# A change to a kernel

A Trainium2 kernel in raw Bass. Each change is traced through the code before it is run; then its result is given, and at the end why.

## The inputs

From the reference program:

~~~python
kernel_name = 'mk_adaln_d1_jaxref_r8_c0910b'
_drawn_inputs = setup_inputs
def setup_inputs(seed: int=0):
    np.random.seed(seed)
    _w = jnp.asarray
    def _L0_attn_setup():
        import jax, jax.numpy as jnp
        import numpy as np
        NUM_HEADS = 16
        BASE = 10000.0
        def _rope(t, cos_t, sin_t):
            k_max = t.shape[-1] // 2
            tr = t.reshape(*t.shape[:-1], k_max, 2)
            x0, x1 = (tr[..., 0], tr[..., 1])
            out = jnp.stack([cos_t * x0 - sin_t * x1, sin_t * x0 + cos_t * x1], axis=-1)
            return out.reshape(t.shape)
        key = jax.random.key(seed)
        ks = jax.random.split(key, 5)
        b, n, c = (4, 512, 128)
        return {'x': jax.random.normal(ks[0], (b, n, c), jnp.float32), 'W_qk': jax.random.normal(ks[1], (2 * c, c), jnp.float32) * 0.02, 'b_qk': jax.random.normal(ks[2], (2 * c,), jnp.float32) * 0.02, 'lepe_w': jax.random.normal(ks[3], (c, 1, 3), jnp.float32) * 0.1, 'lepe_b': jax.random.normal(ks[4], (c,), jnp.float32) * 0.02}
    _L0_attn_in = _L0_attn_setup()
    def _L0_ffn_setup():
        import jax, jax.numpy as jnp
        import numpy as np
        B, N, DIM = (2, 256, 128)
        HEADS, DIM_HEAD, EXPERTS = (8, 64, 8)
        SCALE = DIM_HEAD ** (-0.5)
        key = jax.random.key(seed)
        ks = jax.random.split(key, 6)
        dim_inner = HEADS * DIM_HEAD
        return {'x': jax.random.normal(ks[0], (B, N, DIM), jnp.float32), 'w_q': jax.random.normal(ks[1], (DIM, dim_inner), jnp.float32) * 0.02, 'w_k': jax.random.normal(ks[2], (DIM, dim_inner), jnp.float32) * 0.02, 'w_gate': jax.random.normal(ks[3], (DIM, HEADS * EXPERTS), jnp.float32) * 0.02, 'value_experts': jax.random.normal(ks[4], (EXPERTS, HEADS, DIM, DIM_HEAD), jnp.float32) * 0.02, 'output_experts': jax.random.normal(ks[5], (EXPERTS, HEADS, DIM_HEAD, DIM), jnp.float32) * 0.02}
    _L0_ffn_in = _L0_ffn_setup()
    _L0_c = _w((lambda *s: np.random.randn(*s).astype(np.float32) * 0.05)(4, 128))
    _L0_wmod = _w((lambda *s: np.random.randn(*s).astype(np.float32) * 0.05)(128, 6 * 128) * 128 ** (-0.5))
    _d = {'L0_attn_x': _L0_attn_in['x'], 'L0_attn_W_qk': _L0_attn_in['W_qk'], 'L0_attn_b_qk': _L0_attn_in['b_qk'], 'L0_attn_lepe_w': _L0_attn_in['lepe_w'], 'L0_attn_lepe_b': _L0_attn_in['lepe_b'], 'L0_ffn_w_q': _L0_ffn_in['w_q'], 'L0_ffn_w_k': _L0_ffn_in['w_k'], 'L0_ffn_w_gate': _L0_ffn_in['w_gate'], 'L0_ffn_value_experts': _L0_ffn_in['value_experts'], 'L0_ffn_output_experts': _L0_ffn_in['output_experts'], 'L0_c': _L0_c, 'L0_wmod': _L0_wmod}
    _x0 = _d['L0_attn_x']
    _d['L0_attn_x'] = jax.random.normal(jax.random.fold_in(jax.random.key(seed), 1), (4, 1024, 128), dtype=_x0.dtype)
    del _x0
    return _d
def setup_inputs(seed=0):
    import zlib
    import numpy as np
    out = dict(_drawn_inputs(seed))
    spreads = {}
    factors = {'L0_attn_W_qk': 8.0,
     'L0_attn_b_qk': 24.395,
     'L0_attn_lepe_b': 8.0,
     'L0_ffn_w_q': 8.0,
     'L0_ffn_w_k': 8.0,
     'L0_ffn_w_gate': 8.0,
     'L0_ffn_value_experts': 8.0,
     'L0_ffn_output_experts': 8.0}
    for name, (base, spread) in spreads.items():
        noise = np.random.default_rng([zlib.crc32(name.encode()), seed]).standard_normal(out[name].shape)
        drawn = base * np.exp(spread * noise) if base else spread * noise
        out[name] = jnp.asarray(drawn.astype(out[name].dtype))
    for name, factor in factors.items():
        out[name] = (out[name] * factor).astype(out[name].dtype)
    return out
~~~

## The kernel

This version passes the check below. Parts that the changes do not touch are left out, as marked.

~~~python
from contextlib import ExitStack
import numpy as np
import concourse.bass as bass
from concourse import mybir
B, N, C = 4, 1024, 128
T = N // 128
LH = 16
LD = C // LH
H, K, E = 8, 64, 8
HP = H // 2
EC = E * K // 128
SCALE = float(K) ** -0.5
EPS = 1e-5
MASKED = -1e30
SATURATED = 17.0
MOD_SA, MOD_CA, MOD_GA, MOD_SB, MOD_CB, MOD_GB = range(6)
CONSTS = {"ident": C, "rot": C, "rot_t": C, "same_head": C, "head_of": LH, "rank": E, "expert_of": EC,
          "causal": 128, "causal_t": 128, "row_of": H * 128}
KEPT = 7
CONST_AT = {n: sum(list(CONSTS.values())[:i]) for i, n in enumerate(CONSTS)}
MAX_ORDER = [4, 0, 5, 1, 6, 2, 7, 3]
KEY_ORDER = [0, 4, 1, 5, 2, 6, 3, 7]
HEAD_ORDER = [(what, n) for what, ns in (
    ("max", (0, 1)), ("values", (0, 1)), ("score", (0,)), ("values", (2,)), ("score", (1,)),
    ("max", (2, 3)), ("score", (2,)), ("values", (3,)), ("score", (3,)),
    ("max", (4, 5)), ("values", (4,)), ("score", (4, 5)),
    ("max", (6, 7)), ("values", (5,)), ("score", (6, 7)), ("row", (0,)), ("values", (6, 7)),
) for n in ns]
PROJECTED = [2, 3, 5, 7, 8, 8, 8, 8, 8]
VALUES_MAX = [(t, e) for t in (5, 6) for e in (1, 3, 5, 7)]
P_AT = [128 * (T * j - j * (j - 1) // 2) for j in range(T + 1)]
SMALL_LOADS = 10
DVE_STEPS = 48
def adaln_block(nc, x, w_qk_t, b_q, b_k, lepe_w, lepe_b, w_q, w_k, w_gate, v_exp, o_exp, c_t, w_mod, consts, out):
    f32, bf16, u32, f32r = mybir.dt.float32, mybir.dt.bfloat16, mybir.dt.uint32, mybir.dt.float32r
    ALU, ACT, AX = mybir.AluOpType, mybir.ActivationFunctionType, mybir.AxisListType
    ctx = ExitStack()
    with ctx:
        def sb(name, shape, dt=f32):
            return ctx.enter_context(nc.sbuf_tensor(name, shape, dt))
        per_batch = {}
        def sem(name, per=0):
            made = ctx.enter_context(nc.semaphore(name))
            per_batch[id(made)] = per
            return made
        def own(h):
            return slice(K * (h % 2), K * (h % 2) + K)
        def other(h):
            return own(h + 1)
        def tiles(ap, w=C):
            return ap.rearrange("p (t c) -> p t c", c=w)
        small_loaded = sem("small_loaded")
# ... lines 53 to 64 left out
        hT_ready = sem("hT_ready", 1)
        h2T_ready = sem("h2T_ready", 1)
        hn_ps = sem("hn_ps", 1)
        hn_ready = sem("hn_ready", 1)
        q_ps = sem("q_ps", 1)
        k_ps = sem("k_ps", 1)
        qmin_ready = sem("qmin_ready", 1)
        kmin_ready = sem("kmin_ready", 1)
        qexp_ready = sem("qexp_ready", 1)
        kexp_ready = sem("kexp_ready", 1)
        qT_ready = sem("qT_ready", 1)
        k_ready = sem("k_ready", 1)
        conv_mid = sem("conv_mid", 1)
        conv_ready = sem("conv_ready", 1)
# ... lines 79 to 104 left out
        max_ready = sem("max_ready", T * H)
        maxrow_ps = sem("maxrow_ps", H)
        maxrow_ready = sem("maxrow_ready", H)
        maxrow_in = sem("maxrow_in", 16 * H)
# ... lines 109 to 134 left out
        def const(name, rows=128):
            at, tensor = CONST_AT[name], cst
            if at >= kept:
                at, tensor = at - kept, cst_once
            return tensor[0:rows, at:at + CONSTS[name]]
        ident = const("ident")
        wqk_sb = sb("wqk_sb", [C, 2 * C])
        bq_sb, bk_sb = sb("bq_sb", [C, 1]), sb("bk_sb", [1, C])
        bq1_sb = sb("bq1_sb", [C, 1])
        lw_sb, lb_sb = sb("lw_sb", [C, 3]), sb("lb_sb", [C, 1])
        wq_sb, wk_sb = sb("wq_sb", [C, H * K]), sb("wk_sb", [C, H * K])
        wg_sb = sb("wg_sb", [C, H * E])
        v_w = sb("v_w", [C, E, H * K])
        o_w = sb("o_w", [128, H * EC, C])
        cT_sb, sig_sb, silu_sb = sb("cT_sb", [C, B]), sb("sig_sb", [C, B]), sb("silu_sb", [C, B])
# ... lines 150 to 163 left out
        conv, ke, qe, qT, kn = (spare[:, i * N:(i + 1) * N] for i in range(3, 8))
# ... lines 165 to 171 left out
        hn = v_flat[:, 0:T * (C + 1)].rearrange("p (t c) -> p t c", c=C + 1)
# ... lines 173 to 181 left out
        def wmod_view(m):
            return wmod_sb[:, m * C:(m + 1) * C]
# ... lines 184 to 189 left out
        m8, mrow = sb("m8", [128, 2, T]), sb("mrow", [T, 2, 128], f32r)
        rden = sb("rden", [128, 2, 4])
        PS = ctx.enter_context(nc.psum_tensor("PS", [128, 8 * 512], f32))
        def bank(i, n=1):
            return PS[:, i * 512:(i + n) * 512]
        def max_slot(h, t):
            return bank(4 if h == 0 else 1, 2) if t >= 4 else bank(6 if h == 0 else 0)
        block = ctx.enter_context(nc.Block())
        class Counts:
            def __init__(self, eng, first=0):
                self.eng, self.held, self.start = eng, None, {}
                self.ahead = 0
                self.target = eng.alloc_register(f"{eng.engine.name}_target")
                for per in sorted({p for p in per_batch.values() if p}):
                    self.start[per] = eng.alloc_register(f"{eng.engine.name}_start_{per}")
                    eng.reg_mov(self.start[per], first * per)
# ... lines 206 to 213 left out
            def next_batch(self):
                self.held = None
                for per, register in self.start.items():
                    self.eng.reg_add(register, register, per)
# ... lines 218 to 252 left out
            def deviations():
                for k in range(2):
                    pool.wait_ge(var_ready, upto(var_ready, k + 1))
                    nc.gpsimd.tensor_tensor(rstd[:], ve[:], half_sb[:], ALU.pow).then_inc(rstd_ready, 1)
# ... lines 257 to 265 left out
            def keep_x1():
                pool.wait_ge(x1_ready, upto(x1_ready, 1))
                pool.sem_inc(wait_carried, 1)
                nc.gpsimd.tensor_copy(x1_sb[:], x1_next).then_inc(x1_kept, 1)
# ... lines 270 to 297 left out
        def _(act):
            act.wait_ge(small_loaded, 16 * SMALL_LOADS)
            nc.scalar.activation(sig_sb[:], cT_sb[:], ACT.Exp, scale=-1.0).then_inc(silu_exp_ready, 1)
            act.wait_ge(setup_ready, 1)
            upto = Counts(act)
            def modulated():
                act.wait_ge(xnT_ps, upto(xnT_ps, 1))
                act.wait_ge(mod_picked, upto(mod_picked, 1))
                nc.scalar.activation(hT[:, 1:N + 1], bank(0, 2), ACT.Identity,
                                                      scale=modb[:, MOD_CA:MOD_CA + 1],
                                                      bias=modb[:, MOD_SA:MOD_SA + 1]).then_inc(hT_ready, 1)
                act.wait_ge(hT_ready, upto(hT_ready, 1))
                nc.scalar.activation(conv[:], hT[:, 1:N + 1], ACT.Identity,
                                                      scale=lw_sb[:, 1:2], bias=lb_sb[:]).then_inc(conv_mid, 1)
            def exp_keys():
                act.wait_ge(kmin_ready, upto(kmin_ready, 1))
                nc.scalar.activation(ke, ke, ACT.Exp).then_inc(kexp_ready, 1)
            def exp_queries():
                act.wait_ge(qmin_ready, upto(qmin_ready, 1))
                nc.scalar.activation(qe, qe, ACT.Exp).then_inc(qexp_ready, 1)
            def modulated_2():
                act.wait_ge(xnT_ps, upto(xnT_ps, 2))
                nc.scalar.activation(h2T[:], bank(6, 2), ACT.Identity,
                                                       scale=modb[:, MOD_CB:MOD_CB + 1],
                                                       bias=modb[:, MOD_SB:MOD_SB + 1]).then_inc(h2T_ready, 1)
            def double(h):
                act.wait_ge(oT_ps, upto(oT_ps, h // 2 + 1))
                if h >= 4:
                    act.wait_ge(z_ready, upto(z_ready, EC * (h - 3)))
                src = bank(2, 2)[K * (h % 2):K * (h % 2 + 1)]
                nc.scalar.activation(oT[0:K, h % 4, :], src, ACT.Copy)
                nc.scalar.activation(oT[K:2 * K, h % 4, :], src, ACT.Copy).then_inc(oT_ready, 1)
            def batch(last):
                def upper_parts(h, step):
                    q, k = qk[own(h), 0, h // 2, :], qk[own(h), 1, h // 2, :]
                    if step == 0:
                        if h >= 3:
                            act.wait_ge(score_ps, upto(score_ps, T * (h - 2)))
                        nc.scalar.activation(q_hl[own(h), h % 3, :], q, ACT.Copy).then_inc(q_hi_ready, 1)
                    elif step == 1:
                        nc.scalar.activation(k_hh[own(h), h % 3, :], k, ACT.Copy).then_inc(k_hi_ready, 1)
                    else:
                        nc.scalar.activation(k_hh[other(h), h % 3, :], k, ACT.Copy).then_inc(k_hh_ready, 1)
                def projected(t):
                    act.wait_ge(proj_ps, upto(proj_ps, t + 1))
                    nc.scalar.activation(qk[:, t % 2, t // 2, :], bank(4 + 2 * (t % 2), 2),
                                         ACT.Copy).then_inc(proj_ready, 1)
                projected(0)
                projected(1)
                act.wait_ge(top_ready, upto(top_ready, 1))
                nc.scalar.activation(gate[:], top[:], ACT.Exp, scale=-1.0).then_inc(topexp_ready, 1)
                act.wait_ge(out_stored, upto(out_stored, 0))
                for t in range(T):
                    act.wait_ge(val_ps, upto(val_ps, E * t + 1))
                    nc.scalar.activation(v_sb[:, t, :, 0:K], tiles(bank(E * t % 4), K), ACT.Copy).then_inc(val_first, 1)
                    for n in range(*PROJECTED[t:t + 2]):
                        projected(n)
                    if t == 1:
                        act.wait_ge(proj_ready, upto(proj_ready, 2))
                    if t in (1, 2):
                        for step in range(3):
                            upper_parts(t - 1, step)
                act.wait_ge(proj_ready, upto(proj_ready, 2 * HP))
                act.wait_ge(x1_kept, upto(x1_kept, 1))
                for h in range(H):
                    if h >= 2:
                        act.wait_ge(av_ps, upto(av_ps, 2 * (h - 1)))
                    for n, j in enumerate(KEY_ORDER):
                        act.wait_ge(score_ps, upto(score_ps, T * h + n + 1))
                        src = bank(3, 2)[:, 128 * j:N] if j < 4 else bank(5)[:, 128 * (j - 4):512]
                        nc.scalar.activation(p_sb[:, h % 2, P_AT[j]:P_AT[j + 1]], src, ACT.Exp,
                                             scale=SCALE).then_inc(prob_ready, 1)
                        if n in (1, 3, 5) and h + 2 < H:
                            upper_parts(h + 2, n // 2)
                        if h == H - 1 and n == 1:
                            act.wait_ge(selT_ps, upto(selT_ps, 1))
                            nc.scalar.activation(selT[:], bank(0, 2)[0:H], ACT.Copy).then_inc(selT_ready, 1)
                for what in (double, 0), (double, 1), modulated, (double, 2), (double, 3), exp_keys, exp_queries, \
                        (double, 4), (double, 5), (double, 6), (double, 7), modulated_2:
                    if isinstance(what, tuple):
                        what[0](what[1])
                    elif not last:
                        upto.ahead = 1
                        what()
                        upto.ahead = 0
                act.wait_ge(z_used, upto(z_used, H * EC))
                act.wait_ge(gb_ready, upto(gb_ready, 1))
                nc.scalar.activation(yT, bank(0, 2), ACT.Copy, scale=gb_sb[:]).then_inc(yT_ready, 1)
                upto.next_batch()
            modulated()
            exp_keys()
            exp_queries()
            modulated_2()
            with act.Fori(0, B - 1):
                batch(False)
            batch(True)
        @block.vector
        def _(dve):
# ... lines 396 to 399 left out
            def link0(ins):
                steps[0] += 1
                ins.then_inc(dve_step, 1)
                dve.wait_ge(dve_step, steps[0])
# ... lines 404 to 413 left out
            dve.wait_ge(small_loaded, 16 * SMALL_LOADS)
            v.tensor_copy(ident_b[:], ident)
            v.tensor_copy(causal_b[:], const("causal"))
            v.tensor_copy(causal_tb[:], const("causal_t"))
            v.tensor_copy(row_of_b[:], const("row_of", H))
            v.tensor_scalar(bq1_sb[:], bq_sb[:], 1.0, None, ALU.add)
            dve.wait_ge(silu_exp_ready, 1)
            link0(v.tensor_scalar(sig_sb[:], sig_sb[:], 1.0, None, ALU.add))
            link0(v.reciprocal(sig_sb[:], sig_sb[:]))
            v.tensor_tensor(silu_sb[:], sig_sb[:], cT_sb[:], ALU.mult).then_inc(silu_ready, 1)
            dve.wait_ge(mod_ps_ready, 1)
            link0(v.tensor_copy(mod_sb[:].rearrange("p m b -> p (m b)"), bank(0)[:, 0:6 * B]))
            for m in (MOD_CA, MOD_CB):
# ... lines 427 to 441 left out
            def link(ins):
                links[0] += 1
                ins.then_inc(dve_step, 1)
                dve.wait_ge(dve_step, upto(dve_step, base + links[0] - upto.ahead * DVE_STEPS))
            def variances(src):
                for t in range(T):
                    last = v.bn_stats(stats[:, t, :], src[:, t, :])
                link(last)
                dve.sem_inc(wait_carried, 1)
                for t in range(T):
                    last = v.bn_aggr(mv[:, t, :], stats[:, t, :])
                link(last)
                v.tensor_scalar(ve[:], mv[:, :, 1], EPS, None, ALU.add).then_inc(var_ready, 1)
            def normalised(src, k):
                dve.wait_ge(rstd_ready, upto(rstd_ready, k + 1))
                for t in range(T):
                    v.tensor_scalar(xn[:, t, :], src[:, t, :], mv[:, t, 0:1], rstd[:, t:t + 1],
                                                     ALU.subtract, ALU.mult).then_inc(xn_ready, 1)
            def first_norm(nb):
                link(v.tensor_copy(modb[:], mod_sb[:, :, bass.ds(nb, 1)].rearrange("p m b -> p (m b)")))
                dve.sem_inc(mod_picked, 1)
                dve.wait_ge(x_loaded, upto(x_loaded, 16))
                variances(x_sb)
            def first_norm_2():
                normalised(x_sb, 0)
            def h_natural():
                dve.wait_ge(hn_ps, upto(hn_ps, 1))
                v.tensor_copy(hn[:, :, 0:C], tiles(bank(6, 2)))
                v.memset(hn[:, :, C:C + 1], 1.0).then_inc(hn_ready, 1)
            def keys_min():
                dve.wait_ge(k_ps, upto(k_ps, 1))
                v.tensor_scalar(ke, bank(6, 2), 0.0, None, ALU.min).then_inc(kmin_ready, 1)
            def queries_min():
                dve.wait_ge(q_ps, upto(q_ps, 1))
                v.tensor_scalar(qe, bank(6, 2), bq_sb[:], 0.0, ALU.add, ALU.min).then_inc(qmin_ready, 1)
            def keys():
                dve.wait_ge(kexp_ready, upto(kexp_ready, 1))
                v.scalar_tensor_tensor(kn, bank(6, 2), 1.0, ke, ALU.add, ALU.max).then_inc(k_ready, 1)
            def queries():
                dve.wait_ge(qexp_ready, upto(qexp_ready, 1))
                v.scalar_tensor_tensor(qT, bank(6, 2), bq1_sb[:], qe, ALU.add, ALU.max).then_inc(qT_ready, 1)
            def keys_values():
                dve.wait_ge(kv_ps, upto(kv_ps, 1))
                v.tensor_tensor(kv_sb[:], bank(6)[:, 0:C], const("same_head"), ALU.mult).then_inc(kv_ready, 1)
                link(v.tensor_copy(ksum[:], bank(6)[:, C:C + 1]))
                v.tensor_scalar(kvz[:, C:C + LH], const("head_of"), ksum[:], None, ALU.mult).then_inc(kmean_ready, 1)
            def rotated():
                dve.wait_ge(rkv_ps, upto(rkv_ps, 1))
                v.tensor_copy(rkv_sb[:], bank(7)[:, 0:C]).then_inc(rkv_ready, 1)
            def rotated_back():
                dve.wait_ge(rrkv_ps, upto(rrkv_ps, 1))
                v.tensor_copy(kvz[:, 0:C], bank(6)[:, 0:C]).then_inc(rrkv_ready, 1)
                dve.wait_ge(den_ps, upto(den_ps, 1))
                v.tensor_scalar(den[:], bank(7)[:, 0:T * LH], 1e-6, None, ALU.add).then_inc(den_ready, 1)
                dve.wait_ge(den_ready, upto(den_ready, 1))
                link(v.reciprocal(den[:], den[:]))
            def convolved():
                dve.wait_ge(conv_mid, upto(conv_mid, 1))
                link(v.scalar_tensor_tensor(conv[:], hT[:, 0:N], lw_sb[:, 0:1], conv[:], ALU.mult, ALU.add))
                v.scalar_tensor_tensor(conv[:], hT[:, 2:N + 2], lw_sb[:, 2:3], conv[:],
                                                          ALU.mult, ALU.add).then_inc(conv_ready, 1)
            def attended():
                dve.wait_ge(att_ps, upto(att_ps, 1))
                att_h = att[:].rearrange("p t (h d) -> p (t h) d", d=LD)
                v.tensor_tensor(att_h, tiles(bank(6, 2), LD), den[:].unsqueeze(2).broadcast_to([128, T * LH, LD]),
                                ALU.mult).then_inc(att_ready, 1)
            def residual():
                dve.wait_ge(conv_ps, upto(conv_ps, 1))
                link(v.tensor_tensor(att[:], att[:], tiles(bank(6, 2)), ALU.add))
            def residual_2(nb):
                link(v.tensor_tensor(att[:], att[:], ga_row[:, bass.ds(nb, 1), :].broadcast_to([128, T, C]), ALU.mult))
            def residual_3():
                v.tensor_tensor(x1_next[:], att[:], x_sb[:], ALU.add).then_inc(x1_ready, 1)
            def residual_stats():
                dve.wait_ge(x1_ready, upto(x1_ready, 1))
                variances(x1_next)
            def second_norm():
                normalised(x1_next, 1)
            def batch(b, last):
# ... lines 521 to 531 left out
                v.reciprocal(gate[:], gate[:]).then_inc(gate_ready, 1)
                def maxima(h, ns):
                    for n in ns:
                        t = MAX_ORDER[n]
                        dve.wait_ge(max_ps, upto(max_ps, T * h + n + 1))
                        v.tensor_reduce(m8[:, h % 2, t:t + 1], max_slot(h, t)[:, 0:128 * (t + 1)], AX.X, ALU.max).then_inc(max_ready, 1)
                def max_row(h):
                    dve.wait_ge(maxrow_ps, upto(maxrow_ps, h + 1))
                    if h >= 2:
                        dve.wait_ge(maxrow_in, upto(maxrow_in, 16 * (h - 1)))
                    v.tensor_scalar(mrow[:, h % 2, :], max_slot(h, 0)[0:T, 0:128], -1.0, None,
                                                         ALU.mult).then_inc(maxrow_ready, 1)
                def lower_queries(h):
                    dve.wait_ge(q_hi_ready, upto(q_hi_ready, h + 1))
                    v.tensor_tensor(q_hl[other(h), h % 3, :], qk[own(h), 0, h // 2, :],
                                    q_hl[own(h), h % 3, :].bitcast(f32), ALU.subtract).then_inc(q_lo_ready, 1)
                def upper_queries(h):
                    if h >= 2:
                        dve.wait_ge(score_ps, upto(score_ps, T * (h - 1)))
                    v.tensor_copy(q_hm[own(h), h % 2, :], q_hl[own(h), h % 3, :].bitcast(f32)).then_inc(q_hm_ready, 1)
                for t in range(T):
                    dve.wait_ge(val_first, upto(val_first, t + 1))
                    for e in range(1, E):
                        dve.wait_ge(val_ps, upto(val_ps, E * t + e + 1))
                        dve.sem_inc(wait_carried, 1)
                        pick = mask[:, t * H:(t + 1) * H, e:e + 1].bitcast(u32).broadcast_to([128, H, K])
                        v.copy_predicated(v_sb[:, t, :, 0:K], pick, tiles(bank((E * t + e) % 4), K)).then_inc(val_picked, 1)
                        if (t, e) in VALUES_MAX:
                            maxima(0, (VALUES_MAX.index((t, e)),))
                        if (t, e) == (T - 1, 4):
                            max_row(0)
                        dve.wait_ge(val_picked, upto(val_picked, (E - 1) * t + e))
                    if t == 3:
                        lower_queries(0)
                        upper_queries(0)
                    if t == 4:
                        lower_queries(1)
                v.memset(v_sb[:, :, :, K:K + 1], 1.0).then_inc(mask_ready, 1)
                def heads_out(h, half):
                    dve.wait_ge(av_ps, upto(av_ps, 2 * h + half + 1))
                    src = bank(6 + half)[:, 0:4 * (K + 1)].rearrange("p (t k) -> p t k", k=K + 1)
                    link(v.reciprocal(rden[:, half, :], src[:, :, K]))
                    g = gate[:].rearrange("p (t h) -> p t h", h=H)[:, 4 * half:4 * half + 4, h]
                    link(v.tensor_tensor(rden[:, half, :], rden[:, half, :], g, ALU.mult))
                    v.tensor_tensor(o_sb[:, 4 * half:4 * half + 4, h, :], src[:, :, 0:K],
                                                    rden[:, half, :].unsqueeze(2).broadcast_to([128, 4, K]), ALU.mult).then_inc(o_ready, 1)
                for h in range(H):
                    if h + 1 < H:
                        maxima(h + 1, range(4))
                        upper_queries(h + 1)
                        maxima(h + 1, (4, 5))
                    if h == H - 1:
                        v.tensor_copy(gb_sb[:], modb[:, MOD_GB:MOD_GB + 1]).then_inc(gb_ready, 1)
                        dve.wait_ge(gb_ready, upto(gb_ready, 1))
                        if not last:
                            upto.ahead = 1
                            first_norm(b + 1)
                            upto.ahead = 0
                    if h >= 1:
                        heads_out(h - 1, 0)
                    if h + 1 < H:
                        maxima(h + 1, (6, 7))
                        max_row(h + 1)
                    if h + 2 < H:
                        lower_queries(h + 2)
                    if h >= 1:
                        heads_out(h - 1, 1)
                if not last:
                    upto.ahead = 1
                    first_norm_2()
                    upto.ahead = 0
                heads_out(H - 1, 0)
                between = {5: [h_natural], 8: [keys_min], 10: [keys], 11: [queries_min], 13: [queries],
                           14: [convolved], 16: [keys_values], 18: [rotated], 20: [rotated_back], 22: [attended],
                           23: [residual], 24: [lambda: residual_2(b + 1)], 25: [residual_3], 26: [residual_stats],
                           27: [second_norm]}
                for n in range(H * EC):
                    h, c = divmod(n, EC)
                    if c == 0:
                        dve.wait_ge(oT_ready, upto(oT_ready, h + 1))
                        dve.wait_ge(selB_ps, upto(selB_ps, h + 1))
                    if n >= 4:
                        dve.wait_ge(z_used, upto(z_used, n - 3))
                    v.scalar_tensor_tensor(z[:, n % 4, :], bank(4, 2), const("expert_of")[:, c:c + 1], oT[:, h % 4, :],
                                           ALU.is_equal, ALU.mult).then_inc(z_ready, 1)
                    if n == 2:
                        heads_out(H - 1, 1)
# ... lines 619 to 624 left out
                dve.wait_ge(x1_kept, upto(x1_kept, 1))
                v.tensor_tensor(out_sb, x1_sb[:], tiles(bank(2, 2)), ALU.add).then_inc(out_ready, 1)
                if not last:
                    assert links[0] == DVE_STEPS, links[0]
                upto.next_batch()
            first_norm(0)
            first_norm_2()
            h_natural()
            keys_min()
            keys()
            queries_min()
            queries()
            keys_values()
            rotated()
            convolved()
            rotated_back()
            attended()
# ... lines 642 to 652 left out
        def _(pe):
# ... lines 654 to 662 left out
            upto = Counts(pe)
            def transpose_tiles(first, src, signal, width=128, waits=None):
                for t in range(T):
                    if waits:
                        waits(t)
                    last = nc.tensor.transpose(bank(first, 2)[0:width, t * 128:(t + 1) * 128], src(t), ident)
                last.then_inc(signal, 1)
            def x_turned():
                transpose_tiles(0, lambda t: xn[:, t, :], xnT_ps,
                                waits=lambda t: pe.wait_ge(xn_ready, upto(xn_ready, t + 1)))
            def h_turned():
                pe.wait_ge(hT_ready, upto(hT_ready, 1))
                transpose_tiles(6, lambda t: hT[:, 1 + t * 128:1 + (t + 1) * 128], hn_ps)
            def keys():
                pe.wait_ge(hn_ready, upto(hn_ready, 1))
                for i in range(2):
                    mm(bank(6 + i), ones_sb[:], bk_sb[:].unsqueeze(1).broadcast_to([1, 4, C]), start=True, stop=True)
                    for t in range(4):
                        n = 4 * i + t
                        last = mm(bank(6 + i)[:, t * C:(t + 1) * C], hT[:, 1 + n * 128:1 + (n + 1) * 128],
                                  wqk_sb[:, C:2 * C], start=False, stop=True, skip_group_check=True)
                last.then_inc(k_ps, 1)
            def queries():
                pe.wait_ge(k_ready, upto(k_ready, 1))
                for i in range(2):
                    last = mm(bank(6 + i), wqk_sb[:, 0:C], hT[:, 1 + i * 512:1 + (i + 1) * 512], start=True, stop=True)
                last.then_inc(q_ps, 1)
            def keys_values():
                pe.wait_ge(qT_ready, upto(qT_ready, 1))
                for t in range(T):
                    last = mm(bank(6)[:, 0:C + 1], kn[:, t * C:(t + 1) * C], hn[:, t, :], start=t == 0, stop=t == T - 1)
                last.then_inc(kv_ps, 1)
            def rotated():
                pe.wait_ge(kv_ready, upto(kv_ready, 1))
                mm(bank(7)[:, 0:C], const("rot_t"), kv_sb[:], start=True, stop=True).then_inc(rkv_ps, 1)
# ... lines 698 to 712 left out
            def conv_turned():
                pe.wait_ge(conv_ready, upto(conv_ready, 1))
                pe.wait_ge(att_ready, upto(att_ready, 1))
                transpose_tiles(6, lambda t: conv[:, t * 128:(t + 1) * 128], conv_ps)
            def x1_turned():
                transpose_tiles(6, lambda t: xn[:, t, :], xnT_ps,
                                waits=lambda t: pe.wait_ge(xn_ready, upto(xn_ready, T + t + 1)))
            def projection(t):
                if t >= 2:
                    pe.wait_ge(proj_ready, upto(proj_ready, t - 1))
                w = (wq_sb, wk_sb)[t % 2][:, t // 2 * 128:(t // 2 + 1) * 128]
                for i in range(2):
                    last = mm(bank(4 + 2 * (t % 2) + i), w, h2T[:, i * 512:(i + 1) * 512], start=True, stop=True)
                last.then_inc(proj_ps, 1)
            def batch(last_batch):
                def max_tile(h, n):
                    t = MAX_ORDER[n]
                    if n >= 2:
                        pe.wait_ge(max_ready, upto(max_ready, T * h + n - 1))
                    elif h:
                        pe.wait_ge(max_ready, upto(max_ready, T * h))
                        pe.wait_ge(maxrow_ready, upto(maxrow_ready, h))
                    dst = max_slot(h, t)
                    if n == 0:
                        pe.wait_ge(q_lo_ready, upto(q_lo_ready, h + 1))
                        pe.wait_ge(k_hh_ready, upto(k_hh_ready, h + 1))
                    q = q_hl[:, h % 3, t * 128:(t + 1) * 128]
                    w = 128 * (t + 1)
                    for at in range(0, w, 512):
                        to = min(at + 512, w)
                        mm(dst[:, at:to], q, k_hh[:, h % 3, at:to], start=True, stop=True)
                    mm(dst[:, w - 128:w], ident_b[:], causal_b[:], start=False, stop=True,
                                       skip_group_check=True).then_inc(max_ps, 1)
                def max_row(h):
                    pe.wait_ge(max_ready, upto(max_ready, T * (h + 1)))
                    nc.tensor.transpose(max_slot(h, 0)[0:T, 0:128], m8[:, h % 2, :], ident).then_inc(maxrow_ps, 1)
                def score_tile(h, n):
                    j = KEY_ORDER[n]
                    if n >= 2:
                        pe.wait_ge(prob_ready, upto(prob_ready, T * h + n - 1))
                    else:
                        if h:
                            pe.wait_ge(prob_ready, upto(prob_ready, T * h))
                        pe.wait_ge(maxrow_in, upto(maxrow_in, 16 * (h + 1)))
                    dst, off = (bank(3, 2), 0) if j < 4 else (bank(5), 512)
                    if n == 0:
                        pe.wait_ge(q_hm_ready, upto(q_hm_ready, h + 1))
                        pe.wait_ge(k_lo_ready, upto(k_lo_ready, h + 1))
                    edge = max(512, 128 * (j + 1)) if j < 4 else N
                    spans = [(at, to) for at, to in ((128 * j, edge), (edge, N)) if at < to]
                    for k, q, start in ((k_hh[:, h % 3], q_hl[:, h % 3], True), (k_l1[:, h % 2], q_hm[:, h % 2], False)):
                        for at, to in spans:
                            last = mm(dst[:, at - off:to - off], k[:, j * 128:(j + 1) * 128], q[:, at:to], start=start,
                                      stop=True, skip_group_check=not start)
                    at = 128 * j
                    return mm(dst[:, at - off:at - off + 128], ident_b[:], causal_tb[:], start=False, stop=True,
                              skip_group_check=True)
                def av_tile(h, i):
                    need = 1 + max(KEY_ORDER.index(j) for j in range(i + 1))
                    pe.wait_ge(prob_ready, upto(prob_ready, T * h + need))
                    half = i // 4
                    if i % 4 == 0 and h:
                        pe.wait_ge(o_ready, upto(o_ready, 2 * (h - 1) + half + 1))
                    for j in range(i + 1):
                        at = P_AT[j] + 128 * (i - j)
                        last = mm(bank(6 + half)[:, (i % 4) * (K + 1):(i % 4 + 1) * (K + 1)],
                                  p_sb[:, h % 2, at:at + 128], v_sb[:, j, h, :], start=j == 0, stop=j == i)
                    if i % 4 == 3:
                        last.then_inc(av_ps, 1)
# ... lines 782 to 786 left out
                for t in range(T):
                    for e in range(E):
# ... lines 789 to 796 left out
                                pe.wait_ge(val_first, upto(val_first, t4 + 1))
                        mm(bank(n % 4), h2T[:, t * 128:(t + 1) * 128], v_w[:, e, :],
                                          start=True, stop=True).then_inc(val_ps, 1)
                        if e == 1:
                            for n in range(*PROJECTED[t:t + 2]):
                                projection(n)
                        if (t, e) == VALUES_MAX[0]:
                            pe.wait_ge(proj_ready, upto(proj_ready, 2 * HP))
                        if (t, e) in VALUES_MAX:
                            max_tile(0, VALUES_MAX.index((t, e)))
                        if (t, e) == (T - 1, 3):
                            max_row(0)
                pe.wait_ge(val_picked, upto(val_picked, T * (E - 1)))
                pe.wait_ge(val_first, upto(val_first, T))
                pe.wait_ge(maxrow_ready, upto(maxrow_ready, 1))
                for h in range(H):
                    if h == 1:
                        pe.wait_ge(val_ready, upto(val_ready, T))
                        pe.wait_ge(mask_ready, upto(mask_ready, 1))
                    if h == H - 1:
                        pe.wait_ge(max_ready, upto(max_ready, T * H))
                        pe.wait_ge(maxrow_ready, upto(maxrow_ready, H))
                        transpose_tiles(0, lambda t: sel[:, t * H:(t + 1) * H], selT_ps, width=H)
                    for what, n in HEAD_ORDER:
                        if what == "max" and h + 1 < H:
                            max_tile(h + 1, n)
                        if what == "row" and h + 1 < H:
                            max_row(h + 1)
                        if what == "score" and h < H:
                            score_tile(h, n).then_inc(score_ps, 1)
                        if what == "values" and h >= 1:
                            av_tile(h - 1, n)
                def turn_pair(h):
                    if h:
                        pe.wait_ge(oT_ready, upto(oT_ready, h))
                    pe.wait_ge(o_ready, upto(o_ready, 2 * (h + 2)))
                    transpose_tiles(2, lambda t: o_sb[:, t, h:h + 2, :].rearrange("p h k -> p (h k)"), oT_ps)
                def spread_experts(h):
                    if h:
                        pe.wait_ge(z_ready, upto(z_ready, EC * h))
                    for i in range(2):
                        last = mm(bank(4 + i), row_of_b[:, h * 128:(h + 1) * 128], selT[:, i * 512:(i + 1) * 512],
                                  start=True, stop=True)
                    last.then_inc(selB_ps, 1)
# ... lines 841 to 846 left out
                if not last_batch:
                    upto.ahead = 1
                    x_turned()
                    upto.ahead = 0
                for n in range(4, T):
                    av_tile(H - 1, n)
                between = {1: h_turned, 4: keys, 7: queries, 11: keys_values, 13: rotated,
                           15: rotated_back, 18: attended, 20: conv_turned, 27: x1_turned}
                for n in range(H * EC):
                    h, c = divmod(n, EC)
                    pe.wait_ge(z_ready, upto(z_ready, n + 1))
                    if not last_batch and n == 0:
                        upto.ahead = 1
                        pe.wait_ge(hT_ready, upto(hT_ready, 1))
# ... lines 861 to 863 left out
                                  start=n == 0, stop=n == H * EC - 1)
                    last.then_inc(z_used, 1)
                    if c == 2 and h % 2 == 0 and h + 2 < H:
                        turn_pair(h + 2)
                    if c == 0 and h + 1 < H:
                        spread_experts(h + 1)
                    if n == 1:
                        pe.wait_ge(o_ready, upto(o_ready, 2 * H))
                    if not last_batch and n in between:
                        upto.ahead = 1
                        between[n]()
                        upto.ahead = 0
                if not last_batch:
# ... lines 877 to 916 left out
def kernel(L0_attn_x, L0_attn_W_qk, L0_attn_b_qk, L0_attn_lepe_w, L0_attn_lepe_b, L0_ffn_w_q, L0_ffn_w_k,
# ... lines 918 to 934 left out
    aps = {n: nc.dram_tensor(n, a.shape, mybir.dt.from_np(a.dtype), kind="ExternalInput").ap()
           for n, a in arrays.items()}
    out = nc.dram_tensor("out", (B, N, C), mybir.dt.float32, kind="ExternalOutput").ap()
# ... lines 938 to 940 left out
~~~

## The check

Each version is built for the chip and then run in the instruction-level simulator with its race detector on. The run must end, and the outputs must be finite and agree with the reference within bounds. A version can fail by a data race, a semaphore race, a deadlock, NaN or inf, wrong values, a read of memory that it has not written, or a refusal by the build. The simulator fills memory that was never written with NaN and refuses most reads of bytes that still belong to an earlier tile. The race detector takes semaphore waits and drains, with what follows from them, as order. Queue order serves between TensorE's matmuls and transposes, except in the row-tile case below; on another engine it does not order a compute instruction's write after an earlier compute instruction's read, whatever the distance. It also counts as data races, when nothing orders them, two engines on one PSUM bank and 32-partition quadrant, reads included; two matmuls from different row tiles of one tiling mode into one bank and quadrant; and two Pool instructions in which different Q7 cores both read or both write the same 16 partitions, the cores being counted from each operand's start partition. A wait on an engine's compute instruction covers its earlier compute instructions. Most reads of SBUF or PSUM bytes last written under another tensor's name are refused, padding included.

## Change 1, to the kernel above

~~~diff
--- before.py
+++ after.py
@@ -27,7 +27,10 @@
     ("max", (6, 7)), ("values", (5,)), ("score", (6, 7)), ("row", (0,)), ("values", (6, 7)),
 ) for n in ns]
 PROJECTED = [2, 3, 5, 7, 8, 8, 8, 8, 8]
-VALUES_MAX = [(t, e) for t in (5, 6) for e in (1, 3, 5, 7)]
+VALUES_MAX = {(t, e): (h, n) for h, at in enumerate(
+    (((4, 0), (4, 2), (4, 4), (4, 6), (5, 0), (5, 2), (5, 4), (5, 6)),
+     ((6, 1), (6, 3), (6, 5), (6, 7), (7, 1), (7, 2), (7, 4), (7, 5)))) for n, (t, e) in enumerate(at)}
+VALUES_ROW = {(6, 0): 0, (7, 7): 1}
 P_AT = [128 * (T * j - j * (j - 1) // 2) for j in range(T + 1)]
 SMALL_LOADS = 10
 DVE_STEPS = 48
@@ -68,8 +71,8 @@
         hn_ready = sem("hn_ready", 1)
         q_ps = sem("q_ps", 1)
         k_ps = sem("k_ps", 1)
-        qmin_ready = sem("qmin_ready", 1)
-        kmin_ready = sem("kmin_ready", 1)
+        qneg_ready = sem("qneg_ready", 1)
+        kneg_ready = sem("kneg_ready", 1)
         qexp_ready = sem("qexp_ready", 1)
         kexp_ready = sem("kexp_ready", 1)
         qT_ready = sem("qT_ready", 1)
@@ -140,7 +143,7 @@
         ident = const("ident")
         wqk_sb = sb("wqk_sb", [C, 2 * C])
         bq_sb, bk_sb = sb("bq_sb", [C, 1]), sb("bk_sb", [1, C])
-        bq1_sb = sb("bq1_sb", [C, 1])
+        bq1_sb, bqm_sb = sb("bq1_sb", [C, 1]), sb("bqm_sb", [C, 1])
         lw_sb, lb_sb = sb("lw_sb", [C, 3]), sb("lb_sb", [C, 1])
         wq_sb, wk_sb = sb("wq_sb", [C, H * K]), sb("wk_sb", [C, H * K])
         wg_sb = sb("wg_sb", [C, H * E])
@@ -193,7 +196,7 @@
         def bank(i, n=1):
             return PS[:, i * 512:(i + n) * 512]
         def max_slot(h, t):
-            return bank(4 if h == 0 else 1, 2) if t >= 4 else bank(6 if h == 0 else 0)
+            return bank(4 if h < 2 else 1, 2) if t >= 4 else bank(6 if h < 2 else 0)
         block = ctx.enter_context(nc.Block())
         class Counts:
             def __init__(self, eng, first=0):
@@ -309,12 +312,19 @@
                 act.wait_ge(hT_ready, upto(hT_ready, 1))
                 nc.scalar.activation(conv[:], hT[:, 1:N + 1], ACT.Identity,
                                                       scale=lw_sb[:, 1:2], bias=lb_sb[:]).then_inc(conv_mid, 1)
+            def h_natural():
+                act.wait_ge(hn_ps, upto(hn_ps, 1))
+                nc.scalar.activation(hn[:, :, 0:C], tiles(bank(6, 2)), ACT.Copy).then_inc(hn_ready, 1)
             def exp_keys():
-                act.wait_ge(kmin_ready, upto(kmin_ready, 1))
-                nc.scalar.activation(ke, ke, ACT.Exp).then_inc(kexp_ready, 1)
+                act.wait_ge(k_ps, upto(k_ps, 1))
+                nc.scalar.activation(ke, bank(6, 2), ACT.Relu, scale=-1.0).then_inc(kneg_ready, 1)
+                act.wait_ge(kneg_ready, upto(kneg_ready, 1))
+                nc.scalar.activation(ke, ke, ACT.Exp, scale=-1.0).then_inc(kexp_ready, 1)
             def exp_queries():
-                act.wait_ge(qmin_ready, upto(qmin_ready, 1))
-                nc.scalar.activation(qe, qe, ACT.Exp).then_inc(qexp_ready, 1)
+                act.wait_ge(q_ps, upto(q_ps, 1))
+                nc.scalar.activation(qe, bank(6, 2), ACT.Relu, scale=-1.0, bias=bqm_sb[:]).then_inc(qneg_ready, 1)
+                act.wait_ge(qneg_ready, upto(qneg_ready, 1))
+                nc.scalar.activation(qe, qe, ACT.Exp, scale=-1.0).then_inc(qexp_ready, 1)
             def modulated_2():
                 act.wait_ge(xnT_ps, upto(xnT_ps, 2))
                 nc.scalar.activation(h2T[:], bank(6, 2), ACT.Identity,
@@ -372,8 +382,8 @@
                         if h == H - 1 and n == 1:
                             act.wait_ge(selT_ps, upto(selT_ps, 1))
                             nc.scalar.activation(selT[:], bank(0, 2)[0:H], ACT.Copy).then_inc(selT_ready, 1)
-                for what in (double, 0), (double, 1), modulated, (double, 2), (double, 3), exp_keys, exp_queries, \
-                        (double, 4), (double, 5), (double, 6), (double, 7), modulated_2:
+                for what in (double, 0), (double, 1), modulated, h_natural, exp_keys, (double, 2), (double, 3), \
+                        exp_queries, (double, 4), (double, 5), (double, 6), (double, 7), modulated_2:
                     if isinstance(what, tuple):
                         what[0](what[1])
                     elif not last:
@@ -385,6 +395,7 @@
                 nc.scalar.activation(yT, bank(0, 2), ACT.Copy, scale=gb_sb[:]).then_inc(yT_ready, 1)
                 upto.next_batch()
             modulated()
+            h_natural()
             exp_keys()
             exp_queries()
             modulated_2()
@@ -417,6 +428,7 @@
             v.tensor_copy(causal_tb[:], const("causal_t"))
             v.tensor_copy(row_of_b[:], const("row_of", H))
             v.tensor_scalar(bq1_sb[:], bq_sb[:], 1.0, None, ALU.add)
+            v.tensor_scalar(bqm_sb[:], bq_sb[:], -1.0, None, ALU.mult)
             dve.wait_ge(silu_exp_ready, 1)
             link0(v.tensor_scalar(sig_sb[:], sig_sb[:], 1.0, None, ALU.add))
             link0(v.reciprocal(sig_sb[:], sig_sb[:]))
@@ -464,16 +476,8 @@
                 variances(x_sb)
             def first_norm_2():
                 normalised(x_sb, 0)
-            def h_natural():
-                dve.wait_ge(hn_ps, upto(hn_ps, 1))
-                v.tensor_copy(hn[:, :, 0:C], tiles(bank(6, 2)))
-                v.memset(hn[:, :, C:C + 1], 1.0).then_inc(hn_ready, 1)
-            def keys_min():
-                dve.wait_ge(k_ps, upto(k_ps, 1))
-                v.tensor_scalar(ke, bank(6, 2), 0.0, None, ALU.min).then_inc(kmin_ready, 1)
-            def queries_min():
-                dve.wait_ge(q_ps, upto(q_ps, 1))
-                v.tensor_scalar(qe, bank(6, 2), bq_sb[:], 0.0, ALU.add, ALU.min).then_inc(qmin_ready, 1)
+            def h_ones():
+                v.memset(hn[:, :, C:C + 1], 1.0)
             def keys():
                 dve.wait_ge(kexp_ready, upto(kexp_ready, 1))
                 v.scalar_tensor_tensor(kn, bank(6, 2), 1.0, ke, ALU.add, ALU.max).then_inc(k_ready, 1)
@@ -551,20 +555,24 @@
                     v.tensor_copy(q_hm[own(h), h % 2, :], q_hl[own(h), h % 3, :].bitcast(f32)).then_inc(q_hm_ready, 1)
                 for t in range(T):
                     dve.wait_ge(val_first, upto(val_first, t + 1))
+                    if (t, 0) in VALUES_MAX:
+                        maxima(VALUES_MAX[t, 0][0], (VALUES_MAX[t, 0][1],))
+                    if (t, 0) in VALUES_ROW:
+                        max_row(VALUES_ROW[t, 0])
                     for e in range(1, E):
                         dve.wait_ge(val_ps, upto(val_ps, E * t + e + 1))
                         dve.sem_inc(wait_carried, 1)
                         pick = mask[:, t * H:(t + 1) * H, e:e + 1].bitcast(u32).broadcast_to([128, H, K])
                         v.copy_predicated(v_sb[:, t, :, 0:K], pick, tiles(bank((E * t + e) % 4), K)).then_inc(val_picked, 1)
                         if (t, e) in VALUES_MAX:
-                            maxima(0, (VALUES_MAX.index((t, e)),))
-                        if (t, e) == (T - 1, 4):
-                            max_row(0)
+                            maxima(VALUES_MAX[t, e][0], (VALUES_MAX[t, e][1],))
                         dve.wait_ge(val_picked, upto(val_picked, (E - 1) * t + e))
-                    if t == 3:
+                        if (t, e) in VALUES_ROW:
+                            max_row(VALUES_ROW[t, e])
+                    if t == 2:
                         lower_queries(0)
                         upper_queries(0)
-                    if t == 4:
+                    if t == 3:
                         lower_queries(1)
                 v.memset(v_sb[:, :, :, K:K + 1], 1.0).then_inc(mask_ready, 1)
                 def heads_out(h, half):
@@ -576,9 +584,11 @@
                     v.tensor_tensor(o_sb[:, 4 * half:4 * half + 4, h, :], src[:, :, 0:K],
                                                     rden[:, half, :].unsqueeze(2).broadcast_to([128, 4, K]), ALU.mult).then_inc(o_ready, 1)
                 for h in range(H):
+                    if 2 <= h + 1 < H:
+                        maxima(h + 1, range(4))
                     if h + 1 < H:
-                        maxima(h + 1, range(4))
                         upper_queries(h + 1)
+                    if 2 <= h + 1 < H:
                         maxima(h + 1, (4, 5))
                     if h == H - 1:
                         v.tensor_copy(gb_sb[:], modb[:, MOD_GB:MOD_GB + 1]).then_inc(gb_ready, 1)
@@ -589,7 +599,7 @@
                             upto.ahead = 0
                     if h >= 1:
                         heads_out(h - 1, 0)
-                    if h + 1 < H:
+                    if 2 <= h + 1 < H:
                         maxima(h + 1, (6, 7))
                         max_row(h + 1)
                     if h + 2 < H:
@@ -601,10 +611,9 @@
                     first_norm_2()
                     upto.ahead = 0
                 heads_out(H - 1, 0)
-                between = {5: [h_natural], 8: [keys_min], 10: [keys], 11: [queries_min], 13: [queries],
-                           14: [convolved], 16: [keys_values], 18: [rotated], 20: [rotated_back], 22: [attended],
-                           23: [residual], 24: [lambda: residual_2(b + 1)], 25: [residual_3], 26: [residual_stats],
-                           27: [second_norm]}
+                between = {3: [h_ones], 6: [keys], 10: [queries], 11: [convolved], 13: [keys_values], 15: [rotated],
+                           17: [rotated_back], 19: [attended], 21: [residual], 22: [lambda: residual_2(b + 1)],
+                           23: [residual_3], 25: [residual_stats], 27: [second_norm]}
                 for n in range(H * EC):
                     h, c = divmod(n, EC)
                     if c == 0:
@@ -629,10 +638,8 @@
                 upto.next_batch()
             first_norm(0)
             first_norm_2()
-            h_natural()
-            keys_min()
+            h_ones()
             keys()
-            queries_min()
             queries()
             keys_values()
             rotated()
@@ -745,6 +752,8 @@
                                        skip_group_check=True).then_inc(max_ps, 1)
                 def max_row(h):
                     pe.wait_ge(max_ready, upto(max_ready, T * (h + 1)))
+                    if h == 1:
+                        pe.wait_ge(maxrow_in, upto(maxrow_in, 16))
                     nc.tensor.transpose(max_slot(h, 0)[0:T, 0:128], m8[:, h % 2, :], ident).then_inc(maxrow_ps, 1)
                 def score_tile(h, n):
                     j = KEY_ORDER[n]
@@ -800,27 +809,28 @@
                         if e == 1:
                             for n in range(*PROJECTED[t:t + 2]):
                                 projection(n)
-                        if (t, e) == VALUES_MAX[0]:
+                        if VALUES_MAX.get((t, e)) == (0, 0):
                             pe.wait_ge(proj_ready, upto(proj_ready, 2 * HP))
                         if (t, e) in VALUES_MAX:
-                            max_tile(0, VALUES_MAX.index((t, e)))
-                        if (t, e) == (T - 1, 3):
-                            max_row(0)
+                            max_tile(*VALUES_MAX[t, e])
+                        if (t, e) in VALUES_ROW:
+                            max_row(VALUES_ROW[t, e])
                 pe.wait_ge(val_picked, upto(val_picked, T * (E - 1)))
                 pe.wait_ge(val_first, upto(val_first, T))
-                pe.wait_ge(maxrow_ready, upto(maxrow_ready, 1))
+                pe.wait_ge(max_ready, upto(max_ready, 2 * T))
                 for h in range(H):
                     if h == 1:
                         pe.wait_ge(val_ready, upto(val_ready, T))
                         pe.wait_ge(mask_ready, upto(mask_ready, 1))
+                        pe.wait_ge(maxrow_ready, upto(maxrow_ready, 2))
                     if h == H - 1:
                         pe.wait_ge(max_ready, upto(max_ready, T * H))
                         pe.wait_ge(maxrow_ready, upto(maxrow_ready, H))
                         transpose_tiles(0, lambda t: sel[:, t * H:(t + 1) * H], selT_ps, width=H)
                     for what, n in HEAD_ORDER:
-                        if what == "max" and h + 1 < H:
+                        if what == "max" and 2 <= h + 1 < H:
                             max_tile(h + 1, n)
-                        if what == "row" and h + 1 < H:
+                        if what == "row" and 2 <= h + 1 < H:
                             max_row(h + 1)
                         if what == "score" and h < H:
                             score_tile(h, n).then_inc(score_ps, 1)
@@ -850,8 +860,8 @@
                     upto.ahead = 0
                 for n in range(4, T):
                     av_tile(H - 1, n)
-                between = {1: h_turned, 4: keys, 7: queries, 11: keys_values, 13: rotated,
-                           15: rotated_back, 18: attended, 20: conv_turned, 27: x1_turned}
+                between = {0: h_turned, 2: keys, 5: queries, 9: keys_values, 11: rotated,
+                           13: rotated_back, 16: attended, 18: conv_turned, 26: x1_turned}
                 for n in range(H * EC):
                     h, c = divmod(n, EC)
                     pe.wait_ge(z_ready, upto(z_ready, n + 1))
@@ -867,7 +877,7 @@
                         turn_pair(h + 2)
                     if c == 0 and h + 1 < H:
                         spread_experts(h + 1)
-                    if n == 1:
+                    if n == 0:
                         pe.wait_ge(o_ready, upto(o_ready, 2 * H))
                     if not last_batch and n in between:
                         upto.ahead = 1
~~~

### Trace

1. The hunks, in order.
- `VALUES_MAX` becomes a dict giving (head, n) for heads 0 and 1 at slots (4,0)..(7,5). `VALUES_ROW` is (6,0)→0, (7,7)→1.
- Semaphores `qmin_ready`/`kmin_ready` become `qneg_ready`/`kneg_ready`. New `bqm_sb` [C,1].
- `max_slot`: heads 0 and 1 both use banks 4-5 and 6; later heads use 1-2 and 0.
- ACT gains `h_natural` (bank 6-7 to `hn`) and two-step exps; the tail order changes, and so does the prologue.
- DVE: `bqm_sb` is written, `h_ones` replaces `h_natural`, both mins go, maxima and rows move into the values loop, `between` is renumbered.
- PE: a `maxrow_in` wait in `max_row(1)`, maxima moved, waits `max_ready` 2T and `maxrow_ready` 2, `between` renumbered, the `o_ready` 2H wait at n == 0.

2. Arithmetic of the exps. Old: exp(min(k,0)). New: Relu(-k), then Exp with scale -1, giving exp(-max(-k,0)), the same. Queries: Relu(-q + bqm) with bqm = -b is max(-(q+b),0); the same. ACT may read PSUM and a [128,1] bias. `bqm_sb` is written in DVE setup; ACT reads it after `q_ps`, which follows PE's wait on `k_ready`, a later DVE instruction. The in-place second step waits on `kneg_ready`/`qneg_ready`, so its read is ordered.

3. Are banks 6-7 ordered for the new readers? `h_natural` waits `hn_ps`; PE `keys` overwrites after `hn_ready`. ACT Relu reads after `k_ps`, DVE `keys` reads after `kexp_ready`, PE `queries` writes after `k_ready`. Queries follow the same chain to `qT_ready`. ACT and DVE never read these banks together there.

4. `hn` aliases `v_flat`. In a batch, ACT writes `hn` after `hn_ps` from PE n=0, queued behind all `av_tile(H - 1, n)`, so PE's reads are over. `h_ones` runs at DVE n=3, after `heads_out(H - 1, 1)` at n=2 waited for `av_ps` 16. The two writers touch columns 0..C-1 and column C, which are disjoint. Does anything signal the ones column, since `h_ones` has no `then_inc`? PE `keys_values` waits `qT_ready`, from a later DVE instruction, and a wait covers earlier ones. The next `v_sb` write by ACT follows a `val_ps` from PE behind that read.

5. Values phase, projections first. `PROJECTED` gives projections 2; 3,4; 5,6; 7 for t=0..3, so all eight are issued by t=3. PE at (4,0) waits `proj_ready` 8, which frees banks 4-7. `q_lo_ready` 1 comes from DVE at the end of t=2, after ACT's `upper_parts(0)` at t=1; `q_lo_ready` 2 comes at the end of t=3 after `upper_parts(1)` at t=2. No cycle.

6. Head 0 maxima. n=0 (t=4) uses banks 4-5, n=1 (t=0) bank 6. n=2 at (4,4) waits `max_ready` 1, and n=7 at (5,6) waits 6. DVE reduces at the same (t,e); at (4,0) this is before its e loop, where only `max_ps` 1 is needed and PE has issued it. Row at (6,0): PE waits `max_ready` 8; DVE then waits `maxrow_ps` 1.

7. Head 1. (6,1): PE waits `max_ready` 8 and `maxrow_ready` 1; DVE supplied both. n=4 at (7,1) waits 11; n=5 at (7,2) waits 12, reached by DVE at (6,7); n=7 at (7,5) waits 14, reached at (7,2). Row at (7,7): `max_ready` 16 was given at (7,5). `mrow` and `m8` use slot 1, apart from head 0.

8. Could DMA 0 and DMA 1 both feed a `maxrow_in` wait for 16? PE waits `maxrow_in` 16 before the transpose whose result leads to `maxrow_ready` 2, so DMA 1 cannot supply the first 16. For head 2, `score_tile(1, 0)` waits 32 before `max_row(2)`. The waits are unambiguous.

9. Handover to scores. Scores for head 0 write banks 3-5; PE waited `max_ready` 16, so DVE has left banks 4-5. Bank 6, holding head 1's row, is first overwritten by `av_tile(0, ...)` in loop h=1, after the added `maxrow_ready` 2. Head 2 maxima in banks 0-2 follow the `val_picked` and `val_first` waits. DVE's guards `2 <= h + 1 < H` match PE's.

10. Tail, start. EC=4. PE n=0: `spread_experts(1)` waits `z_ready` 4, then `o_ready` 16. DVE makes z 0..3 without any `z_used` wait and runs `heads_out(H - 1, 1)` after z 2, so both arrive. ACT does doubles 0 and 1, `modulated`, then `h_natural` on PE n=0. `turn_pair(2)` at n=2 needs `oT_ready` 2, already given. `keys` follows, then `exp_keys`, double 2 and double 3.

11. Tail, middle. DVE `keys` at n=6 needs PE n=2. PE n=4's spread needs `z_ready` 8; z 7 needs `z_used` 4 from PE n=3. PE `queries` n=5 needs DVE n=6. DVE `queries` n=10 needs ACT after PE n=5. PE n=8 needs `z_ready` 12, with z 11 needing `z_used` 8 from PE n=7. PE n=9 `keys_values` needs DVE n=10; DVE n=13 needs PE n=9; PE n=11 `rotated` needs DVE n=13; DVE n=15 needs PE n=11; PE n=13 needs DVE n=15; DVE n=17 `rotated_back` needs `rrkv_ps` and `den_ps`.

12. Which PE routine gives `den_ps`? Its lines are left out. Were it `attended` at PE n=16, `spread_experts(5)` there would first want `z_ready` 20 while DVE stood at 18. The DVE pairing of `rrkv_ps` with `den_ps` in `rotated_back`, and `kmean_ready` being available earlier, fit the PE `rotated_back`, but this remains the unseen point.

13. Tail, end. PE n=16 needs `z_ready` 20; z 19 needs `z_used` 16 from PE n=15, and precedes DVE `attended`. PE n=18 `conv_turned` needs `att_ready` from DVE n=19; DVE n=21 needs it back. PE n=24 needs z 27, which precedes `second_norm`; PE n=26 `x1_turned` waits for that `second_norm`, which needs nothing from PE 26. Double 6 needs `z_ready` 12 and double 7 needs 16. No cycle.

14. DVE link count. The removed functions held no `link`, and `h_ones` has none, so `DVE_STEPS` 48 stands. The new semaphores have per-batch count 1 and one increment each.

15. Prologue. ACT `modulated`, `h_natural`, `exp_keys`, `exp_queries` match DVE `h_ones`, `keys`, `queries`. `h_ones` no longer follows `hn_ps`, but nothing printed puts a live reader in that column.

16. Weighing. No printed line gives a race, a wrong count or a cycle. The riskiest new access is head 1's row in bank 6, closed by `pe.wait_ge(maxrow_ready, upto(maxrow_ready, 2))`. The remaining doubt is the placement of `den_ps`, which would show as a deadlock. The forecast is a pass.

Verdict before the run: it passes the check (chance of passing: 80 in 100).

### Result

The version passed the check.

## Why change 1 passed

A near version deadlocked:

~~~text
DeadlockException: Deadlock detected!
simulate(): machine quiescent with 8 timeline(s) still parked — deadlock:
  Core 0: DVE waits for PE, PE waits for DVE.
  The program has branches, so an instruction said to be still to come may never run.
  Core 0: DVE is stuck at I-1697 (TensorReduce, kernel.py:539): max_ps (Sem152) is 8 and must be >= 9. PE I-3637 (Matmult, kernel.py:747) adds 1 on each pass of its loop, and PE is stuck in that loop at I-3716; 127 more instructions would add to it.
[cut]
~~~

From that version to this one:

~~~diff
--- before.py
+++ after.py
@@ -28,6 +28,8 @@
 ) for n in ns]
 PROJECTED = [2, 3, 5, 7, 8, 8, 8, 8, 8]
-VALUES_MAX = {(4 + 2 * h + n // 4, 2 * (n % 4) + (h == 0)): (h, n) for h in range(2) for n in range(T)}
-VALUES_ROW = {(6, 1): 0, (7, 7): 1}
+VALUES_MAX = {(t, e): (h, n) for h, at in enumerate(
+    (((4, 0), (4, 2), (4, 4), (4, 6), (5, 0), (5, 2), (5, 4), (5, 6)),
+     ((6, 1), (6, 3), (6, 5), (6, 7), (7, 1), (7, 2), (7, 4), (7, 5)))) for n, (t, e) in enumerate(at)}
+VALUES_ROW = {(6, 0): 0, (7, 7): 1}
 P_AT = [128 * (T * j - j * (j - 1) // 2) for j in range(T + 1)]
 SMALL_LOADS = 10
@@ -556,4 +558,6 @@
                     if (t, 0) in VALUES_MAX:
                         maxima(VALUES_MAX[t, 0][0], (VALUES_MAX[t, 0][1],))
+                    if (t, 0) in VALUES_ROW:
+                        max_row(VALUES_ROW[t, 0])
                     for e in range(1, E):
                         dve.wait_ge(val_ps, upto(val_ps, E * t + e + 1))
@@ -749,4 +753,6 @@
                 def max_row(h):
                     pe.wait_ge(max_ready, upto(max_ready, T * (h + 1)))
+                    if h == 1:
+                        pe.wait_ge(maxrow_in, upto(maxrow_in, 16))
                     nc.tensor.transpose(max_slot(h, 0)[0:T, 0:128], m8[:, h % 2, :], ident).then_inc(maxrow_ps, 1)
                 def score_tile(h, n):
~~~

The likeliest break is the handover from head 0 to head 1 during the values. `max_tile(1, 0)` makes PE wait for `maxrow_ready` 1, so `max_row(0)` must be issued before it on both engines. Here `VALUES_ROW` puts row 0 at (6,0) and `VALUES_MAX` puts head 1's first tile at (6,1). DVE serves that row through `if (t, 0) in VALUES_ROW`, ahead of its e loop. PE finds `max_ready` 8, given at (5,6), transposes, and DVE answers.

The near version had head 1's n=0 at (6,0) but row 0 at (6,1). PE therefore waited at (6,0) for a row that its own later `max_row(0)` had to start, while DVE's `maxima` at (6,0) waited for the ninth `max_ps`. That is the message: `max_ps` is 8 and must be 9, DVE and PE waiting for each other. The part of the message shown does not print PE's wait. By the code it is `maxrow_ready` 1: DVE had passed its eight reductions, so `max_ready` 8 was met, and `max_row(0)` stood behind this wait on PE's own queue.

The rule comes from the code: each queue runs in order, so a wait cannot be met by work behind it on the same queue. Moving the row to e = 0 without the DVE hook would leave DVE's `max_row(0)` uncalled during the values (not run).

On a chip. No chip run of this version is shown, and a pass in the simulator leaves that open.

The trace in hindsight. The forecast was right. Steps 6 and 7 decided it: row 0 at (6,0) gives `maxrow_ready` 1 before `max_tile(1, 0)` at (6,1), and the waits 11, 12 and 14 recount correctly. Step 12 rested on the left-out PE `rotated_back` and inferred that it gives `den_ps`; the pass shows that no deadlock arises there, without showing the line. Step 15's doubt about a live reader of the ones column is settled for the check only.

To carry over. When per-head work is interleaved into another loop through a schedule table, check that each producer's slot comes before the slot of the first wait on its result, on every engine's queue, and that slots with e = 0 are served where the consumer's loop starts at 1.
